# A change to a kernel

A Trainium2 kernel in raw Bass. Each change is traced through the code before it is run; then its result is given, and at the end why.

## The inputs

The reference program's inputs, by name, type and shape:

~~~text
L0_attn_hidden_states: float32 [4, 2048, 256]
L0_attn_Wq: float32 [256, 256]
L0_attn_bq: float32 [256]
L0_attn_Wk: float32 [256, 256]
L0_attn_bk: float32 [256]
L0_attn_Wv: float32 [256, 256]
L0_attn_bv: float32 [256]
L0_attn_Wproj: float32 [16, 256]
L0_attn_log_bandwidth: float32 [16]
L0_ffn_gate_w: float32 [256, 64]
L0_ffn_shared_gate_w: float32 [256, 1]
L0_ffn_shared_gate_up_w: float32 [256, 1024]
L0_ffn_shared_down_w: float32 [512, 256]
L0_ffn_expert_gate_up_w: float32 [64, 256, 256]
L0_ffn_expert_down_w: float32 [64, 128, 256]
~~~

## The kernel

This version passes the check below. Parts that the changes do not touch are left out, as marked.

~~~python
import itertools
import concourse.bass as bass
from concourse import mybir
from contextlib import ExitStack
fp32 = mybir.dt.float32
u32 = mybir.dt.uint32
i32 = mybir.dt.int32
ALU = mybir.AluOpType
ACT = mybir.ActivationFunctionType
AX = mybir.AxisListType
NB, NT, C, H, D = 4, 2048, 256, 16, 16
KB = NT // 128
NE, CAP, TOPK = 64, 128, 8
NI, NS = 128, 512
TOK = NB * NT
NTILE = TOK // 128
NZB = 5
NTB = 10
VW = KB * C + 16
SLOTS = 256
WEIGHTS = {"fst": 10, "fn": 7, "xT": 7, "v": 7, "z": 8, "zT": 3, "cst": 10, "cn": 7, "xst": 10, "hn": 7, "hT": 7, "lg": 4,
           "rm": 15, "re": 8, "sc": 14, "sm": 5, "sg": 4, "gu": 7, "dn": 4, "S": 2}
PARTS = {"S": 1, "xT": 1, "hT": 1, "mT": 1, "zT": 1, "v": 2, "z": 32, "lg": 4, "gu": 2, "dn": 2}
LAG = 3
PLACES = [
# ... lines 26 to 42 left out
def plan():
    return [filled(q, s, s.count("c")) for q, s in enumerate(PLACES)]
# ... lines 45 to 60 left out
def entries():
    o = []
    for q, (kbs, own, slots) in enumerate(plan()):
        for kind, kb, j in slots:
            if kind in ("a", "b"):
                o += [(q, kind, kb, j), (q, kind, kb, j + 1)]
            else:
                o += [(q, "c", kb, j), (q, "m", kb, j)]
    return o
def view(a, offset, dims):
    return bass.AP(a.tensor, a.offset + offset, [list(a.ap[0])] + [list(d) for d in dims])
def rows_at(blk):
    return 13 + 10 * blk
def rest_at(blk):
    return 51 + 49 * blk
def front_at(f, blk):
    return 7 + 100 * (f - 1) + 9 * blk
def z_at(f, tt):
    return front_at(f, 3) + 21 + 11 * tt // 4
def timetable(b):
# ... lines 81 to 84 left out
    if b:
        p = b - 1
        for k in range(4):
# ... lines 88 to 98 left out
            for m in range(4):
                g = r + 19 + 6 * m
                pe += [(g + 3 * up + c, ("gu", p, k, m, up), c) for up in range(2) for c in range(2)]
                ac += [(g + 7, "gu", p, k, m)]
                dv += [(g + 8, "gu", p, k, m)]
            for i in range(4):
                pe += [(r + 46 + 2 * i + h, ("dn", p, k, i), h) for h in range(2)]
                dv += [(r + 51 + 2 * i, "dn", p, k, i)]
    for f in range(1, NB if b == 0 else 0):
        for k in range(4):
            r = front_at(f, k)
# ... lines 110 to 113 left out
            for i in range(2):
                pe += [(r + 13 + 3 * i + t, ("v", f, k, i), t) for t in range(2)]
                dv += [(r + 18 + 3 * i, "v", f, k, i)]
                sy += [(r + 19 + 3 * i, "vs", f, k, i)]
        if f < NB - 1:
            for tt in range(16):
                pe += [(z_at(f, tt) + 2 * c, ("z", f), 2 * tt + c) for c in range(2)]
# ... lines 121 to 125 left out
    if b == 1:
        f = NB - 1
        for h in range(32):
            pe += [(8 + 11 * h // 8, ("z", f), h)]
# ... lines 130 to 132 left out
        sy += [(61, "zq", f)]
    if b == NB - 1:
        sy += [(206 + 2 * k, "a", b, k) for k in range(2)]
    if b + 1 < NB:
        sy += [(212 + 4 * kb + (22 if kb > 7 else 0), "vl", b + 1, kb) for kb in range(KB)]
    for n in range(NZB, NB * H):
        if (n - NZB) // H == b:
            s = 64 * ((n - NZB) % H // 4) + (57, 58, 62, 63)[(n - NZB) % 4]
# ... lines 141 to 145 left out
def bank_uses():
    use, fills = {}, [0] * 8
    def take(unit, k):
        use[unit] = (k, fills[k])
        fills[k] += 1
    ring = 0
# ... lines 152 to 159 left out
    ring = 0
    for b in range(NB):
        for e in timetable(b)[0]:
            if e[2:] in ((), (0,)):
# ... lines 164 to 182 left out
def fused_units():
    return [("M", p, hh, cc, j) for p in range(2) for hh in range(2) for cc in range(2) for j in range(4)]
def front0_order():
    m = fused_units()
    x = [[("xT", 0, k, 0), ("xT", 0, k, 1)] for k in range(4)]
    o = m[0:16] + x[0] + m[16:24] + x[1] + m[24:32] + x[2] + x[3]
    return o + [("bias",), ("z", 0), ("v", 0, 0, 0), ("v", 0, 0, 1), ("zT", 0)] + [("v", 0, k, i) for k in range(1, 4) for i in range(2)]
def gate_units(b, k):
    return [("gu", b, k, m, up) for m in range(4) for up in range(2)]
def tail_first():
    b = NB - 1
    hT = [[(("hT", b, k, c), 4 + c) for c in range(2)] for k in range(4)]
    lg = [(("lg", b, k), (6, 7, 3, 6)[k]) for k in range(4)]
    mT = [(("mT", b, k), (7, 4, 5, 6)[k]) for k in range(4)]
    gate = [(("gu", b, 0, m, 0), (7, 4, 5, 6)[m]) for m in range(4)]
    up = [(("gu", b, 0, m, 1), m) for m in range(4)]
    o = hT[0] + [lg[0], up[0]] + hT[1] + [up[1]] + hT[2] + [lg[1]] + hT[3] + [mT[0], lg[2], mT[1], lg[3], up[2], mT[2], up[3]]
    return o + [mT[3]] + gate
def tail_middle():
    b = NB - 1
    return [(("pv",), 7), (("fs", 0, 0), 5), (("dn", b, 0, 0), 4), (("fs", 0, 1), 6), (("dn", b, 0, 1), 3), (("dn", b, 0, 2), 2),
            (("dn", b, 0, 3), 1)]
def tail_shared():
    b = NB - 1
    o = []
    for k in range(1, 4):
        o += gate_units(b, k) + [("dn", b, k, i) for i in range(4)]
    return o
def shared_in_step(n):
    o = tail_shared()
    return [u for i, u in enumerate(o) if 1 + 60 * i // len(o) == n]
def slots_in_step(n):
    return [(g, i) for g in range(1, 8) for i in range(2) if n == (3 * i if g == 1 else 8 * g - 10 + 4 * i)]
def hits_in_step(n):
    return [(c, i) for c in range(1, 4) for i in range(2) if n == 16 * c - 14 + 4 * i]
def tail_order():
    o = []
    for n in range(-1, NE + 1):
        o += shared_in_step(n) + [("fs", g, i) for g, i in slots_in_step(n)]
    return o
class Pace:
    def __init__(self, entries):
        self.entries, self.at = entries, 0
    def due(self, slot):
        o = []
        while self.at < len(self.entries) and self.entries[self.at][0] <= slot:
            o.append(self.entries[self.at][1:])
            self.at += 1
        return o
class Count:
    def __init__(self):
        self.n = 0
    def up(self, k=1):
        self.n += k
        return self.n
def build(nc, x, Wq, bq, Wk, bk, WvT, bv, WpT, lbw, gates_w, sgu_w, sdn_w, egu_w, edn_w, out):
    with ExitStack() as ctx:
        pe, act, dve, pool, sp = nc.tensor, nc.scalar, nc.vector, nc.gpsimd, nc.sync
        def sb(name, shape, dt=fp32):
            return ctx.enter_context(nc.sbuf_tensor(name, shape, dt))
        def dram(name, shape):
            return nc.dram_tensor(name, shape, fp32, kind="Internal").ap()
        def sem(name):
            return ctx.enter_context(nc.semaphore(name))
        ZQ = dram("zq_rows", (NB, H, H, 128))
        VD = dram("v_rows", (TOK, C))
        MD = dram("fused_w", (16, 128, 1024))
        XH = dram("h_rows", (TOK + 128, C + NE))
        X1 = dram("x1_rows", (TOK, C))
        Y = [dram(f"y_rows{i}", (TOK + 128, C)) for i in range(2)]
        CUM = dram("cum_rows", (NE, NTILE, 128))
        TB = sb("TB", [128, 9 * NT])
        ZB = sb("ZB", [128, 6 * NT])
        V = sb("V", [128, VW])
        ctxn = sb("ctxn", [128, KB, C])
        scr = sb("scr", [128, 4608])
        XF = sb("XF", [128, 2, NT])
# ... lines 260 to 275 left out
        qb = sb("qb", [128, 2])
        nzk = [sb(f"nzk{i}", [128, C]) for i in range(NB)]
        mhalf = sb("mhalf", [128, 4])
        ebase = sb("ebase", [128, 1])
        st6 = [sb(f"st6{i}", [128, 4, 6]) for i in range(5)]
        mv = [sb(f"mv{i}", [128, 4, 2]) for i in range(5)]
        nrs = [sb(f"nrs{i}", [128, 4]) for i in range(4)]
        mrs = sb("mrs", [128, 16 * (NB - 1)])
        nb = [sb(f"nb{i}", [128, 4]) for i in range(4)]
        ve = [sb(f"ve{i}", [128, 4]) for i in range(5)]
# ... lines 286 to 291 left out
        ps = [ctx.enter_context(nc.psum_tensor(f"ps{i}", [128, 512], fp32)) for i in range(8)]
        full = [sem(f"full{k}") for k in range(8)]
        empty = [sem(f"empty{k}") for k in range(8)]
        use, _ = bank_uses()
        quads, E = plan(), entries()
        begin = [[e[0] for e in E].index(q) for q in range(4 * NB)] + [len(E)]
        first_of, first_abs, first_clamp, last_of = {}, {}, {}, {}
        for e, (q, kind, kb, j) in enumerate(E):
# ... lines 300 to 325 left out
        s_xs = sem("s_xs")
# ... lines 327 to 332 left out
        q_cum = [sem(f"q_cum{i}") for i in range(4)]
# ... lines 334 to 348 left out
        BD = view(Z0, 0, [[128, 16], [1, 128]])
        BDsum = view(Z0, 2048, [[1, 128]])
        wqk = [view(Z0, 4096 + 512 * p, [[C, 2], [1, C]]) for p in range(2)]
        def fused_of(tt):
            return view(T0, 1024 * tt, [[512, 2], [1, 512]])
        def fused_piece(unit):
            _, p, hh, cc, j = unit
            return view(T0, 512 * cc + 256 * p + 128 * hh + 32 * j, [[1024, 16], [1, 32]])
        def mbuf(t):
            return view(S0, 1024 * (t % 3), [[512, 2], [1, 512]])
        def mpiece(h):
            return view(S0, 2048 + 512 * (h % 3), [[1, 512]])
        def piece_loads(h):
            return sum(t % 3 == h % 3 for t in range(32)) + h // 3 + 1
        def x_in(b, k):
            if b == 0:
                return view(ctxn[:, 0, 0:1], 1024 * k, [[512, 2], [256, 2], [1, 256]])
            return view(X0, 512 * k, [[NT, 2], [256, 2], [1, 256]])
        def xT_of(b, k):
            return XF[:, :, 512 * k:512 * k + 512]
        def logits(b, k):
            return view(S0, 260 * k if b == last else 3392, [[NE + 1, 4], [1, NE + 1]])
        def rows4(a):
            return [a[:, i, :] for i in range(4)]
        def x_rows(b, k):
            return [x_in(b, k)[:, i // 2, i % 2, :] for i in range(4)]
        last = NB - 1
        def x_of(b, k):
            return view(E0, 1024 * k, [[256, 4], [1, 256]]) if b == last else view(S0, 1024 * (k % 2), [[256, 4], [1, 256]])
        def x1_of(b, k):
            return view(T0, 1024 * k, [[256, 4], [1, 256]]) if b == last else view(S0, 0, [[256, 4], [1, 256]])
        def h_of(b, k):
            return view(T0, 4096 + 1024 * k, [[256, 4], [1, 256]]) if b == last else view(S0, 1024, [[256, 4], [1, 256]])
        def hT_of(b, k):
            return XF[:, :, 512 * k:512 * k + 512] if b == last else view(X0, 1024 * (k % 2), [[512, 2], [1, 512]])
        def before_hT(b, k):
            if b == last:
                return "dn", b - 1, 3, 3
            if k > 1:
                return "gu", b, k - 2, 3, 1
            return ("gu", b - 1, k + 2, 3, 1) if b else ("z", last)
        def act_of(b):
            return view(T0, 4096, [[512, 4], [1, 512]]) if b == last else view(X0, 2048, [[512, 4], [1, 512]])
        def y_rows(b, k):
            if b == last:
                return rows4(view(T0, 1024 * k, [[256, 4], [1, 256]]))
            return [wv_sb[:, 0, :], wv_sb[:, 1, :], view(S0, 3652, [[1, 256]]), view(S0, 3908, [[1, 256]])]
        def y_of(b, k):
            return view(T0, 1024 * k, [[256, 4], [1, 256]])
        def routing(b, k):
            base, o = (T0, 8192 + 1344 * k) if b == last else (S0, 2048)
            b64 = (TB if b == last else scr)[0:NE, 0:1]
            return (view(base, o, [[64, 4], [1, 64]]), view(base, o + 256, [[64, 4], [1, 64]]),
                    view(base, o + 512, [[65, 4], [1, 65]]), view(base, o + 772, [[8, 4], [1, 8]]),
                    view(base, o + 804, [[1, 4]]), view(base, o + 808, [[1, 4]]), view(b64, o + 812, [[1, 512]]))
        def place(e):
            q = E[e][0]
            return 64 * (q % 4) + sum(E[i][1] != "m" for i in range(begin[q], e))
        def negated(q, i):
            return view(H0, 208 * (q % 2) + 64 * i, [[1, 64]])
        def key_column(q, which, i):
            return view(H0, 416 + 36 * (q % 2) + 12 * which + i, [[1, 1]])
        def row_used(o):
            mine = [e for e in range(begin[o // 4], begin[o // 4 + 1]) if E[e][3] == o % 4]
            a = max(e for e in mine if E[e][1] in ("a", "b"))
            m = max(e for e in mine if E[e][1] == "m")
            return [(s_abs, abs_by[a]), (s_bump, bump_by[m])]
        def piece_done(t):
            f, tt = t // 16 + 1, t % 16
            if tt == 15:
                k, m = use["z", f]
                return full[k], m + 1
            return s_zm, 15 * (f - 1) + tt + 1
        def tile_used(e):
            q, _, _, j = E[e]
            if last_of[q, j] == e:
                k, m = use["q", q, j]
                return full[k], m + 1
            return s_used, used_by[e]
        def block_used(b, kb):
            return tile_used(max(e for e in range(begin[4 * b + 3], begin[4 * b + 4]) if E[e][2] == kb))
        def tile(e):
            if e % NTB == 9:
                return ZB[:, 5 * NT:6 * NT]
            return TB[:, (e % NTB) * NT:(e % NTB + 1) * NT]
        def zrow(n):
            return ZB[:, (n % NZB) * NT:(n % NZB + 1) * NT]
        cT4 = [cT[0][:, :], cT[1][:, :], view(wv_sb[:, 0, 0:1], 0, [[1, 512]]), held[:, :]]
        CS = view(ctxn[:, 0, 0:1], 0, [[128, 32], [1, 128]])
# ... lines 438 to 447 left out
        GC = view(E0, 3008, [[128, 4], [1, 128]])
        t2_ = view(E0, 3520, [[128, 4], [1, 128]])
        order = [32 * (g % 2) + 8 * (g // 2) + i for g in range(8) for i in range(8)]
        NX = 6
        AHEAD = NX - 2
        wplace = [view(S0, 1040 + 768 * i, [[1, 768]]) for i in range(4)] + [view(T0, 14720 + 768 * i, [[1, 768]]) for i in range(2)]
        wplace += [view(T0, 6144 + 768 * i, [[1, 768]]) for i in range(2)] + [view(T0, 8192 + 768 * i, [[1, 768]]) for i in range(6)]
        NW = len(wplace)
# ... lines 456 to 462 left out
        WX = 8192
# ... lines 464 to 473 left out
        def chain_of(n):
            return n % 2
        def added_before(n):
            return sum(chain_of(i) == chain_of(n) for i in range(n))
        NF = 5
        NG = NTILE // 4
        NX1 = 9
        NY = 10
        AHEAD_Y = 8
# ... lines 483 to 488 left out
        def sync_program():
# ... lines 490 to 517 left out
            sync_tail()
        def sync_stage(what, b, k=0, i=0):
            if what == "zb":
                n, src_b, g = b, b // H, b % H
# ... lines 522 to 567 left out
            elif what == "a":
                if b == last:
                    for w in row_used(NB * H - 5):
                        sp.wait_ge(*w)
                elif k > 1:
# ... lines 573 to 583 left out
            elif what == "xl":
# ... lines 585 to 589 left out
                sp.dma_start(x1_of(b, k), X1v[4 * b + k]).then_inc(q_xl, 16)
            elif what == "x1":
                sp.wait_ge(s_xs, 4 * b + k + 1)
                sp.dma_start(X1v[4 * b + k], x1_of(b, k) if b == last else x_of(b, k)).then_inc(q_x1[k], 16)
            elif what == "h":
                sp.wait_ge(s_h, 4 * b + k + 1)
                sp.dma_start(XHv[4 * b + k][:, :, 0:C], h_of(b, k)).then_inc(q_h[k], 16)
            elif what == "cum":
                kk, m = use["mT", b, k]
                sp.wait_ge(empty[kk], m + 1)
                sp.dma_start(CUM[:, 16 * b + 4 * k:16 * b + 4 * k + 4, :].rearrange("e i t -> e (i t)"),
                             routing(b, k)[6]).then_inc(q_cum[k], 16)
            elif what == "w2":
                sp.wait_ge(s_wn, 4 * b + k + 1)
                sp.dma_start(XHv[4 * b + k][:, :, C:C + NE], routing(b, k)[0]).then_inc(q_w2[k], 16)
            elif what == "y":
                kk, m = use["dn", b, k, 3]
                sp.wait_ge(empty[kk], m + 1)
                for i in range(2):
                    src = view(y_rows(b, k)[2 * i], 0, [[256, 2], [1, 256]])
                    sp.dma_start(Yv[0][4 * b + k][:, 2 * i:2 * i + 2, :], src).then_inc(q_y, 16)
        def sync_expert(n):
            s = n % NW
            if n >= NW:
                k, m = use["ed", n - NW]
                sp.wait_ge(full[k], m + 1)
            sp.dma_start(wgu[s], egu_w[order[n]].rearrange("(k p) f -> p k f", p=128)).then_inc(q_ew[s], 16)
            sp.dma_start(wdn[s], edn_w[order[n]]).then_inc(q_ew[s], 16)
        def sync_x1(n, done):
            if n == 8:
                for i in range(4):
                    sp.dma_start(x1s[n][i], X1v[n][:, i, :]).then_inc(done, 16)
            else:
                r = x1s[n][0]
                sp.dma_start(view(r, 0, [[256, 4], [1, 256]]), X1v[n]).then_inc(done, 16)
        def sync_cum(h, i, j):
            sp.dma_start(CS[64 * h + i:64 * h + j],
                         CUM[32 * h:32 * h + 32, i:j].rearrange("e i t -> i e t")).then_inc(q_cs, 16)
        def sync_tail():
            b = last
            sp.wait_ge(*tile_used(len(E) - 1))
            for k in range(2, 4):
                sp.dma_start(x_of(b, k), xT_v[b, k]).then_inc(q_a[k], 16)
            sp.wait_ge(q_y, 384)
            for k in range(4):
                sp.wait_ge(q_h[k], 48)
                sp.wait_ge(q_w2[k], 48)
                sp.wait_ge(q_cum[k], 48)
            for n in range(6):
                sync_expert(n)
            sync_stage("x1", b, 0)
            sync_stage("h", b, 0)
            sync_stage("x1", b, 1)
            sync_stage("h", b, 1)
            sync_stage("x1", b, 2)
            sync_stage("x1", b, 3)
            for h in range(2):
                sync_cum(h, 0, 48)
            sync_stage("h", b, 2)
            sync_stage("h", b, 3)
            for k in range(4):
                sync_stage("cum", b, k)
            for k in range(3):
                sp.wait_ge(q_cum[k], 64)
            for h in range(2):
                sync_cum(h, 48, 60)
            sp.wait_ge(q_cum[3], 64)
            for h in range(2):
                sync_cum(h, 60, 64)
            for k in range(4):
                sync_stage("w2", b, k)
            for k in range(4):
                sp.wait_ge(q_x1[k], 64)
                sp.wait_ge(q_h[k], 64)
                for c in range(2):
                    kk, mm = use["hT", b, k, c]
                    sp.wait_ge(full[kk], mm + 1)
            for n in range(6, 8):
                sync_expert(n)
            for k in range(4):
                sp.wait_ge(q_w2[k], 64)
            for n in range(8, NW):
                sync_expert(n)
            for o in range(NB * H - 4, NB * H):
                for w in row_used(o):
                    sp.wait_ge(*w)
            for n in range(NW, NE):
                sync_expert(n)
                if n % 4 == 2 and n // 4 - 4 in range(NX1):
                    sync_x1(n // 4 - 4, q_px)
            sp.wait_ge(s_idx, 16)
            for n in range(NX1, NG):
                k, m = use["ed", 48 + 2 * (n - NX1)]
                sp.wait_ge(full[k], m + 1)
                sync_x1(n, q_px)
            k, m = use["dn", b, 3, 3]
            sp.wait_ge(full[k], m + 1)
            for c in range(2):
# ... lines 688 to 703 left out
        def sync_load(n, c):
            if n >= NY and c == 0:
                sp.wait_ge(q_o[n - NY], 16)
            sp.dma_start(yt[n % NY][c], Yv[c][n]).then_inc(q_f[n % NY], 16)
        def whole(out_, w, moving, start, stop):
            return pe.matmul(out_, w, moving, start=start, stop=stop)
        def columns4(out_, w, moving, start, stop):
            for c in range(4):
                r = slice(32 * c, 32 * c + 32)
                ins = pe.matmul(out_[r, :], w[:, r], moving, start=start, stop=stop)
            return ins
        def flip(unit, src4, c):
            k, m = use[unit]
            for i in range(4):
                ins = pe.transpose(ps[k][:, 128 * i:128 * i + 128], src4[i][:, 128 * c:128 * c + 128], ident[:, :])
            ins.then_inc(full[k], 1)
        def tensor_stage(unit, part=None):
            for p in range(PARTS[unit[0]]) if part is None else (part,):
                tensor_part(unit, p)
# ... lines 723 to 817 left out
        def tensor_quad_out(q, t):
            kk, mm = use["q", q, t]
            k, m = use["qt", q, t]
            pe.wait_ge(empty[kk], mm + 1)
            if m:
                pe.wait_ge(empty[k], m)
            for i in range(4):
                ins = pe.transpose(ps[k][:, 128 * i:128 * i + 128], (cT4[t] if q == 15 else cT[t % 2])[:, 128 * i:128 * i + 128],
                                   ident[:, :])
            ins.then_inc(full[k], 1)
        def tensor_fused(unit):
            k, m = use[unit]
            _, p, hh, cc, j = unit
            if m:
                pe.wait_ge(empty[k], m)
            pe.wait_ge(q_w, 224)
            r = slice(32 * j, 32 * j + 32)
            pe.matmul(ps[k][:, :], wqk[p][r, hh, 128 * cc:128 * cc + 128], BD[r, :, 32 * j:32 * j + 32],
                      start=True, stop=True).then_inc(full[k], 1)
        def tensor_bias():
            k, m = use["bias",]
            pe.wait_ge(empty[k], m)
            pe.wait_ge(s_bds, 1)
            for hh in range(2):
                pe.matmul(ps[k][:, hh:hh + 1], BDsum, bqc[:, hh:hh + 1], start=True, stop=True)
                ins = pe.matmul(ps[k][:, 128 + 128 * hh:256 + 128 * hh], view(bkc[:, hh:hh + 1], 0, [[0, 128]]), BDsum,
                                start=True, stop=True)
            ins.then_inc(full[k], 1)
# ... lines 846 to 859 left out
        def tensor_program():
            for unit in front0_order():
# ... lines 862 to 865 left out
                else:
                    tensor_stage(unit)
            upper = [min(e for e in range(begin[4 * b], begin[4 * b + 4]) if E[e][2] >= 8) for b in range(NB)]
            for b in range(NB):
                pace = Pace(timetable(b)[0])
                if b == 0:
# ... lines 872 to 893 left out
        def tensor_slots(g, i):
            h, c = g % 2, g // 2
            rows_ = slice(64 * h, 64 * h + 64)
            k, m = use["fs", g, i]
            k7, m7 = use["pk", g, i]
            pe.wait_ge(s_hit, 2 * c + i + 1)
            pe.wait_ge(empty[k], m)
            pe.wait_ge(empty[k7], m7)
            pe.wait_ge(s_pick, 1)
            e0 = 32 * h + 8 * c + 4 * i
            for j in range(4):
                e_ = 8 * c + 4 * i + j
                a = pe.matmul(ps[k][:, 128 * j:128 * j + 128], hit[rows_, e_, :], CS[rows_, e_, :], start=True, stop=True)
                d = pe.matmul(ps[7][:, 2 * (e0 + j):2 * (e0 + j) + 2], hit[rows_, e_, :], pick[rows_, :], start=True, stop=True)
            a.then_inc(full[k], 1)
            d.then_inc(full[7], 1)
        def tensor_tail():
            k, m = use["q", 15, 0]
            pe.wait_ge(empty[k], m + 1)
            for i in range(17):
                pe.matmul(ps[k][:, :], ident[:, :], wsgu[:, 0, 0:512], start=True, stop=True)
            for unit, _ in tail_first():
                tensor_stage(unit)
            k, m = use["pv",]
            pe.wait_ge(empty[k], m)
            pe.wait_ge(s_shift, 1)
            pe.wait_ge(q_cs, 96)
            pe.matmul(ps[7][:, 0:32], shift, CS[:, :, 127], start=True, stop=True).then_inc(full[7], 1)
            tensor_slots(0, 0)
            tensor_stage(("dn", last, 0, 0))
            tensor_slots(0, 1)
            for i in range(1, 4):
                tensor_stage(("dn", last, 0, i))
            for n in range(-1, NE + 1):
                if n + 1 < NE:
                    e = n + 1
                    k, m = use["et", e]
                    pe.wait_ge(empty[k], m)
                    pe.wait_ge(q_xe[e % NX], 16 * (e // NX + 1))
                    for c in range(2):
                        ins = pe.transpose(ps[k][:, 128 * c:128 * c + 128], xe[e % NX][:, 128 * c:128 * c + 128], ident[:, :])
                    ins.then_inc(full[k], 1)
                if 0 <= n < NE:
                    k, m = use["eg", n]
                    kk, mm = use["et", n]
                    pe.wait_ge(empty[k], m)
                    pe.wait_ge(empty[kk], mm + 1)
# ... lines 941 to 969 left out
        def scalar_stage(what, b, k=0, m=0):
            if what in ("xT", "hT"):
                bank, u = use[what, b, k, 1]
                act.wait_ge(full[bank], u + 1)
                if what == "hT":
                    kk, mm = use[before_hT(b, k)]
                    act.wait_ge(full[kk], mm + 1)
                dst = (xT_of if what == "xT" else hT_of)(b, k)
                act.activation(dst[:, 1, :], ps[bank][:, :], ACT.Copy).then_inc(empty[bank], 1)
            elif what == "qc":
                bank, u = use["q", 15, k]
                act.wait_ge(full[bank], u + 1)
                if k < 2:
                    kk, mm = use["qt", 14, 2 + k]
                    act.wait_ge(full[kk], mm + 1)
                elif k == 2:
                    act.wait_ge(q_y, 384)
                act.activation(cT4[k], ps[bank][:, :], ACT.Copy).then_inc(empty[bank], 1)
            elif what in ("cn", "hn"):
                act.wait_ge(s_crs if what == "cn" else s_xrs, 4 * b + k + 1)
                src = rows4(ctxn[:, 4 * k:4 * k + 4, :] if what == "cn" else x1_of(b, k))
                dst = src if what == "cn" else rows4(h_of(b, k))
                for i in range(4):
                    ins = act.activation(dst[i], src[i], ACT.Identity, bias=nb[k][:, i:i + 1], scale=rs[k][:, i:i + 1])
                ins.then_inc(s_cn if what == "cn" else s_h, 1)
            elif what == "hT2":
                kk, mm = use[before_hT(b, k)]
                act.wait_ge(full[kk], mm + 1)
                for c in range(2):
                    bank, u = use["hT", b, k, c]
                    act.wait_ge(full[bank], u + 1)
                    act.activation(hT_of(b, k)[:, c, :], ps[bank][:, :], ACT.Copy).then_inc(empty[bank], 1)
            elif what == "ex":
                act.wait_ge(s_e, 4 * b + k + 1)
                E4 = routing(b, k)[2]
                act.activation(E4, E4, ACT.Exp).then_inc(s_ex, 1)
            elif what == "gu":
                bank, u = use["gu", b, k, m, 0]
                act.wait_ge(full[bank], u + 1)
                if k and m == 0:
                    kk, mm = use["dn", b, k - 1, 3]
                    act.wait_ge(full[kk], mm + 1)
                elif m == 0 and b != last:
                    kk, mm = use[("dn", b - 1, 3, 3) if b else ("z", last)]
                    act.wait_ge(full[kk], mm + 1)
                elif m == 0:
                    for i in range(2):
                        act.wait_ge(q_h[i], 64)
                        for c in range(2):
                            kk, mm = use["hT", b, i, c]
                            act.wait_ge(full[kk], mm + 1)
                act.activation(act_of(b)[:, m, :], ps[bank][:, :], ACT.Silu).then_inc(empty[bank], 1)
        def scalar_program():
# ... lines 1023 to 1037 left out
            for unit in front0_order():
                if unit[0] == "xT" and unit[3]:
                    scalar_stage("xT", 0, unit[2])
                elif unit[0] == "M" and unit[4] != 3:
                    k, m = use[unit]
                    act.wait_ge(full[k], m + 1)
                    act.activation(fused_piece(unit), view(ps[k][:, 0:1], 0, [[32, 16], [1, 32]]), ACT.Copy).then_inc(empty[k], 1)
            for b in range(NB):
                pace = Pace(timetable(b)[2])
                act.wait_ge(s_nz, b + 1)
# ... lines 1048 to 1051 left out
                    for w in pace.due(place(e) - 1):
                        scalar_stage(*w)
                    if kind not in ("a", "b"):
                        continue
                    if first_abs[q, j] == e:
                        act.wait_ge(q_zb[head % NZB], 16 * (head // NZB + 1))
                    if e >= NTB:
                        act.wait_ge(*tile_used(e - NTB))
                    elif e < 8:
                        act.wait_ge(q_ms[e // 2], 16)
                    act.activation(tile(e), zrow(head), ACT.Abs, bias=nzk[b][:, kb * H + g:kb * H + g + 1],
                                   scale=1.0).then_inc(s_abs, 1)
                for w in pace.due(SLOTS + 64):
                    scalar_stage(*w)
            scalar_tail()
        def scalar_tail():
            b = last
            for k in range(4):
                scalar_stage("qc", b, k)
            for k in range(3):
                scalar_stage("cn", b, k)
            scalar_stage("hn", b, 0)
            scalar_stage("hT2", b, 0)
            scalar_stage("cn", b, 3)
            scalar_stage("hn", b, 1)
            scalar_stage("hn", b, 2)
            scalar_stage("hT2", b, 1)
            scalar_stage("hn", b, 3)
            scalar_stage("hT2", b, 2)
            scalar_stage("hT2", b, 3)
            for k in range(4):
                scalar_stage("ex", b, k)
            for m in range(4):
                scalar_stage("gu", b, 0, m)
            for n in range(-1, NE + 1):
                if 0 <= n < NE:
                    k, m = use["eg", n]
                    act.wait_ge(full[k], m + 1)
                    if n >= 2:
                        kk, mm = use["ed", n - 2]
                        act.wait_ge(full[kk], mm + 1)
                    act.activation(ae[n % 2], ps[k][:, 0:128], ACT.Silu).then_inc(s_es, 1)
                if n > 0:
                    e = n - 1
                    k, m = use["ed", e]
                    act.wait_ge(full[k], m + 1)
                    if e >= NX:
                        act.wait_ge(q_sc[chain_of(e - NX)], 16 * (added_before(e - NX) + 1))
                    act.activation(ye[e % NX], ps[k][:, 0:256], ACT.Copy,
                                   scale=xe[e % NX][:, C + order[e]:C + order[e] + 1]).then_inc(empty[k], 1)
                if n >= 0:
                    for unit in shared_in_step(n - 1):
                        if unit[0] == "gu" and unit[4] == 0:
                            scalar_stage("gu", b, unit[2], unit[3])
            for n in range(NG):
                act.wait_ge(s_nm, n + 1)
                for i in range(4):
                    k, m = use["ys", n, i // 2]
                    ins = act.activation(yt[n % NY][0][:, i, :], ps[k][:, 256 * (i % 2):256 * (i % 2) + 256], ACT.Identity,
                                         bias=nm[n][:, i:i + 1], scale=rs[n % NF][:, i:i + 1])
                    if i % 2:
                        ins.then_inc(empty[k], 1)
        def vector_stats(s, src4, done, v, half=None):
            rows = (0, 1, 2, 3) if half is None else (2 * half, 2 * half + 1)
            for i in rows:
                ins = dve.bn_stats(st6[s][:, i, :], src4[i])
            ins.then_inc(s_v, 1)
            v.up()
            if half is None:
                vector_moments(s, done, v)
        def vector_moments(s, done, v):
            dve.wait_ge(s_v, v.n)
            for i in range(4):
                ins = dve.bn_aggr(mv[s][:, i, :], st6[s][:, i, :])
            ins.then_inc(done, 1)
        def vector_norm(s, dst4, src4, done, half):
            for i in (2 * half, 2 * half + 1):
                ins = dve.tensor_scalar(dst4[i], src4[i], mv[s][:, i, 0:1], rs[s][:, i:i + 1],
                                        ALU.subtract, ALU.mult)
            if half:
                ins.then_inc(done, 1)
        def vector_both(v, what, b, k):
            vector_stage(v, what, b, k, 0)
            vector_stage(v, what, b, k, 1)
            if what in ("fst", "cst", "xst"):
                vector_stage(v, what, b, k, 2)
        def vector_stage(v, what, b, k=0, i=0):
            if what == "S":
                bank, u = use["S", b]
# ... lines 1141 to 1190 left out
            elif what == "cn":
# ... lines 1192 to 1196 left out
                if i:
                    ins.then_inc(s_xs, 1)
            elif what == "xs":
                if k == 0:
                    dve.wait_ge(*tile_used(len(E) - 1))
                dve.wait_ge(s_cn, k + 1)
                dve.wait_ge(q_a[k], 16 * (b + 1))
                dve.tensor_tensor(x1_of(b, k), x_of(b, k), ctxn[:, 4 * k:4 * k + 4, :], ALU.subtract).then_inc(s_xs, 1)
            elif what == "xst":
                if b == last:
                    dve.wait_ge(s_xs, 4 * b + k + 1)
                else:
                    dve.wait_ge(q_xl, 16 * (4 * b + k + 1))
# ... lines 1210 to 1225 left out
            elif what == "lg":
# ... lines 1227 to 1230 left out
                if b == k == 0:
                    dve.wait_ge(q_zq, 32 * NB)
                    for j in range(2):
                        dve.wait_ge(q_vs[j], 16 * 4 * last)
                dve.tensor_copy(logits(b, k),
                                view(ps[bank][:, 0:1], 0, [[65, 4], [1, 65]])).then_inc(empty[bank], 1)
            elif what == "rm":
# ... lines 1238 to 1240 left out
                if b != last and (b or k):
                    dve.wait_ge(q_w2[(k - 1) % 4], 16 * (b + (k > 0)))
                    dve.wait_ge(q_cum[(k - 1) % 4], 16 * (b + (k > 0)))
                for t in range(4):
                    ins = dve.max(mx[:, t, :], logits(b, k)[:, t, 0:NE])
# ... lines 1246 to 1304 left out
        def vector_quad_copy(q, t):
            bank, u = use["q", q, t]
            dve.wait_ge(full[bank], u + 1)
            if q or t > 1:
                k, m = use["qt", q if t > 1 else q - 1, (t - 2) % 4]
                dve.wait_ge(full[k], m + 1)
            dve.tensor_copy(cT[t % 2][:, :], ps[bank][:, :]).then_inc(empty[bank], 1)
        def vector_quad_scale(q, t):
            bank, u = use["qt", q, t]
            b = q // 4
            dve.wait_ge(full[bank], u + 1)
            if b and q % 4 == 0 and t == 0:
                dve.wait_ge(s_xs, 4 * b)
            dve.tensor_tensor(view(ctxn[:, 0, 0:1], 64 * (q % 4) + 16 * t, [[C, 4], [4 * C, 4], [1, 16]]),
                              view(ps[bank][:, 0:1], 0, [[128, 4], [32, 4], [1, 16]]),
                              view(Sq[q % 2][:, 0:1], 16 * t, [[0, 4], [0, 4], [1, 16]]), ALU.subtract).then_inc(empty[bank], 1)
        def vector_program():
# ... lines 1322 to 1344 left out
            for unit in front0_order():
# ... lines 1346 to 1366 left out
                elif unit[0] == "v":
                    vector_stage(v, *unit)
            for b in range(NB):
                pace = Pace(timetable(b)[1])
                dve.wait_ge(s_nz, b + 1)
                for n in range(begin[4 * b], begin[4 * b + 4]):
# ... lines 1373 to 1380 left out
                    for e in pace.due(place(n)):
                        vector_stage(v, *e)
                    if kind in ("c", "m"):
                        vector_clamp(n)
                    elif kind == "a" or n % 2:
                        T = tile(n) if kind == "a" else view(tile(n - 1), 0, [[1, 2 * NT]])
                        dve.wait_ge(s_abs, abs_by[n])
                        dve.tensor_scalar(T, T, 1.0, 1.0, ALU.min, ALU.subtract).then_inc(s_bump, 1)
                for e in pace.due(SLOTS + 64):
                    vector_stage(v, *e)
            vector_tail(v)
        def vector_clamp(e):
# ... lines 1393 to 1404 left out
            dve.tensor_scalar(tile(e), zrow(head), key_column(q, low, i), key_column(q, low + 1, i),
                              ALU.max, ALU.min).then_inc(s_bump, 1)
        def vector_hits(c, i, v):
            sl = slice(8 * c + 4 * i, 8 * c + 4 * i + 4)
            s4 = view(iof, 0, [[0, 4], [1, 128]])
            end = view(CS[:, sl, 127:128], 0, [[128, 4], [0, 128]])
            dve.tensor_tensor(hit[:, sl, :], s4, view(prev_c, 8 * c + 4 * i, [[1, 4], [0, 128]]), ALU.is_ge)
            dve.wait_ge(s_hit, 2 * c + i)
            dve.tensor_tensor(t2_, s4, end, ALU.is_lt).then_inc(s_v, 1)
            dve.wait_ge(s_v, v.up())
            dve.tensor_tensor(hit[:, sl, :], hit[:, sl, :], t2_, ALU.mult).then_inc(s_hit, 1)
        def vector_slots(g, i, v):
            h, c = g % 2, g // 2
            k, m = use["fs", g, i]
            k7, m7 = use["pk", g, i]
            e0 = 32 * h + 8 * c + 4 * i
            sl = slice(e0, e0 + 4)
            dve.wait_ge(full[k7], m7 + 1)
            dve.tensor_scalar(tf[:, sl], view(ps[7][:, 0:1], 2 * e0 + 1, [[2, 4]]), nsc, sc8, ALU.mult, ALU.add).then_inc(s_v, 1)
            dve.wait_ge(s_v, v.up())
            dve.tensor_tensor(ta[:, sl], view(ps[7][:, 0:1], 2 * e0, [[2, 4]]), tf[:, sl], ALU.add).then_inc(empty[7], 1)
            dve.wait_ge(full[k], m + 1)
            dve.tensor_scalar(GC, view(ps[k][:, 0:1], 0, [[128, 4], [1, 128]]), scol[:, 0:1], None, ALU.is_le).then_inc(empty[k], 1)
            dve.wait_ge(empty[k], m + 1)
            dve.tensor_reduce(off[:, sl], GC, AX.X, ALU.add).then_inc(s_v, 1)
            dve.wait_ge(s_v, v.up())
            dve.tensor_tensor(tf[:, sl], off[:, sl], ta[:, sl], ALU.add).then_inc(s_v, 1)
            dve.wait_ge(s_v, v.up())
            dve.tensor_copy(idx2[:, sl], tf[:, sl]).then_inc(s_idx, 1)
        def vector_gates(v):
            dve.wait_ge(s_ex, 4 * NB)
            dve.tensor_scalar(sg[:, 0:16], view(routing(last, 0)[2][:, 0, 64:65], 0, [[1344, 4], [65, 4]]), 1.0, None,
                              ALU.add).then_inc(s_v, 1)
            dve.wait_ge(s_v, v.up())
            dve.reciprocal(sg[:, 0:16], sg[:, 0:16]).then_inc(s_v, 1)
            v.up()
        def vector_tail(v):
# ... lines 1442 to 1444 left out
            for k in range(3):
                vector_both(v, "cst", b, k)
            vector_stage(v, "xs", b, 0)
            vector_both(v, "xst", b, 0)
            vector_both(v, "cst", b, 3)
            for k in range(1, 4):
                vector_stage(v, "xs", b, k)
                vector_both(v, "xst", b, k)
            for h in range(2):
                dve.tensor_scalar(pick[64 * h:64 * h + 64, 0:1], scol[64 * h:64 * h + 64, :], 128.0,
                                  -8064.0 - 8192.0 * h, ALU.mult, ALU.add)
            dve.memset(pick[:, 1:2], 1.0)
            dve.tensor_scalar(nsc, scol[:, 0:1], -1.0, None, ALU.mult)
            dve.tensor_scalar(sc8, scol[:, 0:1], 8064.0, None, ALU.add).then_inc(s_pick, 1)
            for k in range(4):
                vector_stage(v, "lg", b, k)
                vector_stage(v, "rm", b, k)
                vector_stage(v, "re", b, k)
                if k == 1:
                    vector_stage(v, "sc", b, 0)
            for k in range(1, 4):
                vector_stage(v, "sc", b, k)
            for k in range(3):
                vector_stage(v, "sm", b, k)
            vector_gates(v)
            vector_stage(v, "sm", b, 3)
            for m in range(3):
                vector_stage(v, "gu", b, 0, m)
            k, m = use["pv",]
            dve.wait_ge(full[k], m + 1)
            dve.tensor_copy(prev_c, ps[7][:, 0:32]).then_inc(empty[7], 1)
            dve.wait_ge(empty[7], m + 1)
            dve.wait_ge(s_pick, 1)
            dve.wait_ge(s_iota, 1)
            vector_hits(0, 0, v)
            vector_stage(v, "gu", b, 0, 3)
            vector_hits(0, 1, v)
            for i in range(2):
                vector_slots(0, i, v)
            for i in range(4):
                vector_stage(v, "dn", b, 0, i)
            for n in range(-1, NE + 1):
                if n + 1 < NE:
                    e = n + 1
                    k, m = use["et", e]
                    dve.wait_ge(full[k], m + 1)
                    if e >= 2:
                        kk, mm = use["eg", e - 2]
                        dve.wait_ge(full[kk], mm + 1)
                    dve.tensor_copy(xeT[e % 2], view(ps[k][:, 0:1], 0, [[128, 2], [1, 128]])).then_inc(empty[k], 1)
                if 0 <= n < NE:
                    k, m = use["eg", n]
                    dve.wait_ge(s_es, n + 1)
                    dve.tensor_tensor(ae[n % 2], ae[n % 2], ps[k][:, 128:256], ALU.mult).then_inc(empty[k], 1)
                for c, i in hits_in_step(n):
                    vector_hits(c, i, v)
                for unit in shared_in_step(n - 1):
                    if unit[0] == "dn":
                        vector_stage(v, "dn", b, unit[2], unit[3])
                    elif unit[4]:
                        vector_stage(v, "gu", b, unit[2], unit[3])
                for g, i in slots_in_step(n - 1):
                    vector_slots(g, i, v)
# ... lines 1508 to 1527 left out
        def vector_sums(n, v):
            for h in range(2):
                k, m = use["ys", n, h]
                dve.wait_ge(full[k], m + 1)
            vector_stats(n % NF, [ps[use["ys", n, i // 2][0]][:, 256 * (i % 2):256 * (i % 2) + 256] for i in range(4)], s_omv, v)
        def pool_rstd(s, moments, n, done, p, eps=1e-5):
            pool.wait_ge(moments, n)
            pool.tensor_scalar(ve[s][:, :], view(mv[s][:, 0, 1:2], 0, [[2, 4]]), eps, None, ALU.add).then_inc(s_p, 1)
            pool.wait_ge(s_p, p.up())
            pool.tensor_tensor(rs[s][:, :], ve[s][:, :], mhalf[:, 0:4], ALU.pow).then_inc(done, 1)
        def pool_affine(s, moments, n, done, p, eps=1e-5):
            pool.wait_ge(moments, n)
            pool.tensor_scalar(nb[s][:, :], view(mv[s][:, 0, 0:1], 0, [[2, 4]]), -1.0, None, ALU.mult)
            pool.tensor_scalar(ve[s][:, :], view(mv[s][:, 0, 1:2], 0, [[2, 4]]), eps, None, ALU.add).then_inc(s_p, 1)
            pool.wait_ge(s_p, p.up())
            pool.tensor_tensor(rs[s][:, :], ve[s][:, :], mhalf[:, 0:4], ALU.pow).then_inc(s_p, 1)
            pool.wait_ge(s_p, p.up())
            pool.tensor_tensor(nb[s][:, :], nb[s][:, :], rs[s][:, :], ALU.mult).then_inc(done, 1)
        def pool_minus(s, n, p, eps):
            pool.wait_ge(s_cmv, n + 1)
            pool.tensor_scalar(ve[s][:, :], view(mv[s][:, 0, 1:2], 0, [[2, 4]]), eps, None, ALU.add).then_inc(s_p, 1)
            pool.wait_ge(s_p, p.up())
            pool.tensor_tensor(rs[s][:, :], ve[s][:, :], mhalf[:, 0:4], ALU.pow).then_inc(s_p, 1)
            pool.wait_ge(s_p, p.up())
            pool.tensor_tensor(mrs[:, 4 * n:4 * n + 4], view(mv[s][:, 0, 0:1], 0, [[2, 4]]), rs[s][:, :], ALU.mult)
            pool.tensor_scalar(nrs[s][:, :], rs[s][:, :], -1.0, None, ALU.mult).then_inc(s_crs, 1)
        def pool_route(b, k):
            R4, M4, E4, mx, sm, sg4, cm = routing(b, k)
            if b != last:
                pool.wait_ge(s_e, 4 * b + k + 1)
                pool.tensor_tensor(E4[:, :, 64:65], view(ebase[:, 0:1], 0, [[0, 4], [0, 1]]), E4[:, :, 64:65],
                                   ALU.pow).then_inc(s_eg, 1)
                pool.tensor_tensor(E4[:, :, 0:64], view(ebase[:, 0:1], 0, [[0, 4], [0, 64]]), E4[:, :, 0:64],
                                   ALU.pow).then_inc(s_ex, 1)
            pool.wait_ge(s_ex, 4 * b + k + 1)
            pool.tensor_tensor(R4, E4[:, :, 0:64], M4, ALU.mult).then_inc(s_w0, 1)
        def pool_weights(b, k):
            R4, M4, E4, mx, sm, sg4, cm = routing(b, k)
            pool.wait_ge(s_sm, 4 * b + k + 1)
            pool.tensor_tensor(R4, R4, view(sm, 0, [[1, 4], [0, 64]]), ALU.mult).then_inc(s_wn, 1)
        def pool_program():
# ... lines 1569 to 1585 left out
            pool_keys(1)
            for b in range(NB):
                if b:
                    for k in range(4):
# ... lines 1590 to 1600 left out
                else:
                    for n in range(4, 4 * NB):
                        pool_rstd(n % 4, s_fmv, n + 1, s_frs, p)
                        if n % 4 == 3:
# ... lines 1605 to 1609 left out
            pool_affine(3, s_cmv, 4 * b + 4, s_crs, p, 1e-5 * NT * NT)
            for k in range(1, 4):
                pool_affine(k, s_xmv, 4 * b + k + 1, s_xrs, p)
            pool.wait_ge(s_xs, 4 * NB)
            pool.iota(ioi, pattern=[[1, 128]], base=0, channel_multiplier=0).then_inc(s_p, 1)
            pool.wait_ge(s_p, p.up())
            pool.tensor_copy(iof, ioi).then_inc(s_iota, 1)
            pool.memset(shift, 0.0).then_inc(s_p, 1)
            pool.wait_ge(s_p, p.up())
            pool.affine_select(out=shift, in_=shift, compare_op=ALU.not_equal, fill=1.0, base=1,
                               pattern=[[-1, 128]], channel_multiplier=1).then_inc(s_p, 1)
            pool.wait_ge(s_p, p.up())
            pool.memset(shift[:, 64:65], 0.0).then_inc(s_shift, 1)
            for k in range(4):
                pool_route(b, k)
                pool_weights(b, k)
            for k in range(4):
                pool.wait_ge(q_h[k], 64)
                pool.wait_ge(q_w2[k], 64)
                pool.wait_ge(q_cum[k], 64)
            pool.wait_ge(q_zero, 48)
            for n in range(AHEAD):
                pool_gather(n)
            for n in range(-1, NE + 1):
                if 0 <= n and n + AHEAD < NE:
                    pool_gather(n + AHEAD)
                if n > 1:
                    pool_add(n - 2)
            pool_add(NE - 1)
            for n in range(NG):
                s = n % NF
# ... lines 1641 to 1653 left out
        def pool_keys(q):
            if q == 4 * NB:
                return
            b, own = q // 4, quads[q][0]
# ... lines 1658 to 1675 left out
        def pool_gather(n):
            s = n % NX
            pool.wait_ge(s_idx, 2 * (n // 8) + 1 + n % 8 // 4)
            if n >= NX:
                k, m = use["ed", n - NX]
                pool.wait_ge(empty[k], m + 1)
            pool.indirect_dma_start(xe[s], None, XH, bass.IndirectOffsetOnAxis(
                ap=idx2[:, order[n]:order[n] + 1].bitcast(u32), axis=0)).then_inc(q_xe[s], 16)
# ... lines 1684 to 1702 left out
_A = 'L0_attn_'
_F = 'L0_ffn_'
def kernel(**inputs):
# ... lines 1706 to 1723 left out
    for n, a in lay.items():
        a = _np.ascontiguousarray(a)
        arrays["in_" + n] = a
        args.append(nc.dram_tensor("in_" + n, a.shape, _mybir.dt.from_np(a.dtype), kind="ExternalInput").ap())
    out = nc.dram_tensor("out_0", (4, 2048, 256), _mybir.dt.float32, kind="ExternalOutput").ap()
# ... lines 1729 to 1732 left out
~~~

## The check

Each version is built for the chip and then run in the instruction-level simulator with its race detector on. The run must end, and the outputs must be finite and agree with the reference within bounds. A version can fail by a data race, a semaphore race, a deadlock, NaN or inf, wrong values, a read of memory that it has not written, or a refusal by the build. The simulator fills memory that was never written with NaN and refuses most reads of bytes that still belong to an earlier tile.

## Change 1, to the kernel above

~~~diff
--- before.py
+++ after.py
@@ -200,8 +200,7 @@
     return o + [mT[3]] + gate
 def tail_middle():
     b = NB - 1
-    return [(("pv",), 7), (("fs", 0, 0), 5), (("dn", b, 0, 0), 4), (("fs", 0, 1), 6), (("dn", b, 0, 1), 3), (("dn", b, 0, 2), 2),
-            (("dn", b, 0, 3), 1)]
+    return [(("pv",), 7), (("fs", 0, 0), 5), (("fs", 0, 1), 6), (("dn", b, 0, 0), 4), (("dn", b, 0, 1), 3)]
 def tail_shared():
     b = NB - 1
     o = []
@@ -209,6 +208,8 @@
         o += gate_units(b, k) + [("dn", b, k, i) for i in range(4)]
     return o
 def shared_in_step(n):
+    if n == -1:
+        return [("dn", NB - 1, 0, i) for i in (2, 3)]
     o = tail_shared()
     return [u for i, u in enumerate(o) if 1 + 60 * i // len(o) == n]
 def slots_in_step(n):
@@ -622,8 +623,8 @@
             else:
                 r = x1s[n][0]
                 sp.dma_start(view(r, 0, [[256, 4], [1, 256]]), X1v[n]).then_inc(done, 16)
-        def sync_cum(h, i, j):
-            sp.dma_start(CS[64 * h + i:64 * h + j],
+        def sync_cum(eng, h, i, j):
+            eng.dma_start(CS[64 * h + i:64 * h + j],
                          CUM[32 * h:32 * h + 32, i:j].rearrange("e i t -> i e t")).then_inc(q_cs, 16)
         def sync_tail():
             b = last
@@ -637,27 +638,17 @@
                 sp.wait_ge(q_cum[k], 48)
             for n in range(6):
                 sync_expert(n)
-            sync_stage("x1", b, 0)
             sync_stage("h", b, 0)
-            sync_stage("x1", b, 1)
+            sp.wait_ge(s_xs, 4 * NB)
+            for h in range(2):
+                sync_cum(sp, h, 0, 48)
             sync_stage("h", b, 1)
-            sync_stage("x1", b, 2)
-            sync_stage("x1", b, 3)
-            for h in range(2):
-                sync_cum(h, 0, 48)
             sync_stage("h", b, 2)
             sync_stage("h", b, 3)
             for k in range(4):
-                sync_stage("cum", b, k)
-            for k in range(3):
-                sp.wait_ge(q_cum[k], 64)
-            for h in range(2):
-                sync_cum(h, 48, 60)
-            sp.wait_ge(q_cum[3], 64)
-            for h in range(2):
-                sync_cum(h, 60, 64)
+                sync_stage("w2", b, k)
             for k in range(4):
-                sync_stage("w2", b, k)
+                sync_stage("x1", b, k)
             for k in range(4):
                 sp.wait_ge(q_x1[k], 64)
                 sp.wait_ge(q_h[k], 64)
@@ -920,9 +911,8 @@
             pe.wait_ge(q_cs, 96)
             pe.matmul(ps[7][:, 0:32], shift, CS[:, :, 127], start=True, stop=True).then_inc(full[7], 1)
             tensor_slots(0, 0)
-            tensor_stage(("dn", last, 0, 0))
             tensor_slots(0, 1)
-            for i in range(1, 4):
+            for i in range(2):
                 tensor_stage(("dn", last, 0, i))
             for n in range(-1, NE + 1):
                 if n + 1 < NE:
@@ -1064,6 +1054,12 @@
                 for w in pace.due(SLOTS + 64):
                     scalar_stage(*w)
             scalar_tail()
+        def scalar_counts(k):
+            kk, m = use["mT", last, k]
+            act.wait_ge(empty[kk], m + 1)
+            act.wait_ge(s_xs, 4 * NB)
+            act.dma_start(CUM[:, 16 * last + 4 * k:16 * last + 4 * k + 4, :].rearrange("e i t -> e (i t)"),
+                          routing(last, k)[6]).then_inc(q_cum[k], 16)
         def scalar_tail():
             b = last
             for k in range(4):
@@ -1079,8 +1075,20 @@
             scalar_stage("hn", b, 3)
             scalar_stage("hT2", b, 2)
             scalar_stage("hT2", b, 3)
-            for k in range(4):
-                scalar_stage("ex", b, k)
+            scalar_stage("ex", b, 0)
+            scalar_stage("ex", b, 1)
+            scalar_counts(0)
+            scalar_stage("ex", b, 2)
+            scalar_stage("ex", b, 3)
+            for k in range(1, 4):
+                scalar_counts(k)
+            for k in range(3):
+                act.wait_ge(q_cum[k], 64)
+            for h in range(2):
+                sync_cum(act, h, 48, 60)
+            act.wait_ge(q_cum[3], 64)
+            for h in range(2):
+                sync_cum(act, h, 60, 64)
             for m in range(4):
                 scalar_stage("gu", b, 0, m)
             for n in range(-1, NE + 1):
@@ -1468,7 +1476,7 @@
                 vector_stage(v, "sm", b, k)
             vector_gates(v)
             vector_stage(v, "sm", b, 3)
-            for m in range(3):
+            for m in range(4):
                 vector_stage(v, "gu", b, 0, m)
             k, m = use["pv",]
             dve.wait_ge(full[k], m + 1)
@@ -1476,12 +1484,11 @@
             dve.wait_ge(empty[7], m + 1)
             dve.wait_ge(s_pick, 1)
             dve.wait_ge(s_iota, 1)
-            vector_hits(0, 0, v)
-            vector_stage(v, "gu", b, 0, 3)
-            vector_hits(0, 1, v)
+            for i in range(2):
+                vector_hits(0, i, v)
             for i in range(2):
                 vector_slots(0, i, v)
-            for i in range(4):
+            for i in range(2):
                 vector_stage(v, "dn", b, 0, i)
             for n in range(-1, NE + 1):
                 if n + 1 < NE:
@@ -1622,6 +1629,7 @@
             pool.memset(shift[:, 64:65], 0.0).then_inc(s_shift, 1)
             for k in range(4):
                 pool_route(b, k)
+            for k in range(4):
                 pool_weights(b, k)
             for k in range(4):
                 pool.wait_ge(q_h[k], 64)
~~~

### Trace

1. The diff in order.
 - `tail_middle` reorders units: banks `pv` 7, `fs 0,0` 5, `fs 0,1` 6, `dn` 0 and 1 in banks 4 and 3.
 - `shared_in_step(-1)` now yields `dn` 2 and 3.
 - `sync_cum` takes an engine.
 - `sync_tail` loses the `cum` stages and the CS loads 48..64. It moves `x1` behind `w2`, and adds a wait on `s_xs` before CS 0..48.
 - `tensor_tail` issues both slots, then two `dn`.
 - `scalar_counts` is new: Activation issues the CUM stores (`q_cum`).
 - `scalar_tail` interleaves these with `ex`, then issues the CS loads (`q_cs`).
 - `vector_tail` runs four `gu`, both hits, and two `dn`.
 - Pool runs all routes, then all weights.

2. CS memory. `CS = view(ctxn[:, 0, 0:1], 0, [[128, 32], [1, 128]])` covers 4096 elements, all of `ctxn` (16*256). Could a CS load land before `xs` has read `ctxn`? The last reader is `dve.tensor_tensor(x1_of(b, k), x_of(b, k), ctxn[...]).then_inc(s_xs, 1)`, which brings `s_xs` to 16 at k=3. SP waits `s_xs, 4 * NB` = 16 before CS 0..48, and Activation waits the same in `scalar_counts`. Both loads come after the last read.

3. CS data. Columns 48..60 need tiles 48+4k for k=0..2, and 60..64 need k=3. Activation waits `q_cum[k]` 64 for k=0..2 before the first pair and `q_cum[3]` 64 before the second. Each `q_cum[k]` gets 16 per batch, so 64 is the full total of four stores. Columns 0..48 need totals of 48, and SP waits for 48 on all four. `q_cs` receives 2+2+2 DMAs, 96, and PE waits 96, the full total; it does not matter that two engines issue them.

4. Source of the CUM store. `routing(last, k)[6]` lies at TB offset 8192+1344k+812, and is guarded by `empty[kk] >= m+1` for the `mT` bank, as the removed `cum` stage did. The engine may issue it: per the Trainium skill's DMA page, DMAs issued from ACT are HWDGE, and the copy is plain.

5. Deadlock on Activation. `scalar_counts(0)` sits after `ex` 1 and waits for `mT` 0. DVE issues `sc` 0 after `re` 1; `re` comes before the `ex` stages that follow it in demand, and PE issues `mT` 0 after `hT` 3, which Activation has already emptied. `ex` 2 and 3 need `s_e` from DVE `re` 2 and 3, and DVE reaches them without needing `gu`. `scalar_counts(1..3)` then need `sc` 1..3, also ahead of `sm`. Nothing in this printed chain waits for Activation's later `gu`.

6. Deadlock on Pool and SP. Pool's `pool_route(3)` needs `s_ex` 16, now before `pool_weights(0)`. DVE `sm` 0 needs Pool's route results, and `vector_gates` needs `s_ex` 16; Activation gives all `ex` before its CS waits. SP's `w2` waits `s_wn`, then `x1` waits `s_xs`, already 16. Activation's `gu` m=0 waits `q_h[0]` and `q_h[1]` at 64, issued by SP before `w2`. No cycle.

7. DVE and PE order. Both run slots before the `dn` group; `tail_middle` lists the same order. `dn` 2 and 3 are handled by DVE at n=0 through `shared_in_step(n - 1)`; Activation filters on `gu`. The PE lines that serve shared units, and the bank assignment in `bank_uses`, are left out. The `dn` stage that overwrites T0 where late `x1` stores read is left out too, so no claim is made on it.

8. `q_cum` now has two issuers. Batches 0..2 are stored by `sync_stage("cum")` on SP; batch 3 is stored by Activation. SP holds `sp.wait_ge(q_cum[k], 48)` in `sync_tail`. Can Activation's increment of 16 arrive while the batch 2 store has not finished, so that 48 is met by the wrong one? Before the change both the wait and the last store sat in SP's order, so the increment always followed the wait.

9. Look for an order into Activation for k=0..2. DVE's `rm` for b=2 waits `q_cum[(k - 1) % 4]` at `16 * (b + (k > 0))`: k=1 waits `q_cum[0]` 48, k=2 waits `q_cum[1]` 48, k=3 waits `q_cum[2]` 48. DVE later frees `mT` of the last batch, which Activation waits for. So those stores have finished before Activation's store.

10. For k=3, `rm` with b=2, k=0 waits `q_cum[3]` only at 32. The wait for 48 would come at b=3, k=0, but the condition `b != last` drops it. The printed wait at 48 on `q_cum[3]` is SP's alone. Does anything SP issues after it reach Activation before `scalar_counts(3)`? After that wait SP issues experts, `h`, CS 0..48, `w2`, `x1`. Activation's waits before `scalar_counts(3)` are `full` of `q` and `hT`, `s_crs`, `s_xrs`, `s_e`, `empty` of `mT`, `s_xs`, and `q_y` 384. `q_h` 64 is waited only in `gu`, later. The `q_a` loads for k=2 and 3 are issued before SP's `q_cum` waits.

11. Does `q_y` 384 help? It shows that y stores were completed, and those are issued by SP possibly after the batch 2 `cum` store. The DMA page of the Trainium skill states that completion is not FIFO per issuing engine, and that two DMAs sharing one semaphore in flight can meet a wait with each other's increments. On those two statements alone, `q_y` is not shown to prove that the `cum` store landed. The buffers differ as well (`scr` for batch 2, TB for the last), so no reuse of one buffer by both stores orders them.

12. Consequence if nothing orders them: `q_cum[3]` may pass 48 with partial counts of both stores, after which SP reads CUM 0..48 although the batch 2 store may be unfinished. It would then be a wait that different increments can meet. Left-out DVE lines in `vector_tail` or the routing stages might hold a wait that orders it.

13. Weighing. CS over `ctxn`, the waits around `q_cs`, and the engine orders close. The likely remaining fault is the unordered increment of `q_cum[3]` against SP's wait at 48, present on every schedule as a missing order, so the race detector is expected to report a semaphore race first.

Verdict before the run: it fails with a semaphore race (chance of passing: 36 in 100).

### Result

The version failed with a data race.

~~~text
RaceCondition: Single-core race (core 0)
WRITE(TB) without proper synchronization with prior op READ(TB) that updates q_cum0 to 64, but this WRITE only waited on q_cum0 >= 48. Both are SDMA packets (numbered per (queue, engine) ring, over the whole run, in the order their producers registered them): prior is packets on HWDGE queue of Activation (qActDynamicHW) engines 0,1,2,3,4,5,6,7,8,9,10,11,12,13,14,15 (#10 on engine 0); current is packets on HWDGE queue of SP (qSPDynamicHW) engines 0,1,2,3,4,5,6,7,8,9,10,11,12,13,14,15 (#408 on engine 0): different DMA queues, and nothing but a waited semaphore orders packets across queues. Remed [cut]
Prior Instruction I-15474 : ACT DMACopy wait:S[s_xs]>=16 out=[dt.float32@cum_rows_set+6144:[[8192, 64], [1, 512]]] in=[dt.float32@TB_set+9004:[[18432, 64], [1, 512]]] queue=qActDynamicHW mode=Copy oob_is_err=True cce_op=AluOpType.bypass single_packet=False ant_dge_precooked=False  update:S[q_cum0]+=16
Current Instruction I-1137 :  SP DMACopy out=[dt.float32@TB_set+8960:[[18432, 128], [256, 2], [1, 256]]] in=[dt.float32@in_egu_w_set+2162688:[[256, 128], [32768, 2], [1, 256]]] queue=qSPDynamicHW mode=Copy oob_is_err=True cce_op=AluOpType.bypass single_packet=False ant_dge_precooked=True  update:S[q_ew9]+=16
~~~

## Trying a fix

The prior READ is Activation's `scalar_counts(0)` store: TB 9004 is 8192 + 812, and 512 words reach 9515. The WRITE is SP's `wgu[9]` load at 8192 + 768 = 8960, two blocks of 256, so they overlap. The change dropped SP's `q_cum` waits at 64 with its `cum` stages; its last wait is 48. Experts 8 to 13 cover 8192 to 12799, so the stores at 10348 and 11692 are exposed too. SP needs 64 on `q_cum` before expert 8; the `q_w2` loop there is the latest place covering them all. The message is cut after "Remed". Moving the stores also left the order of the increment of `q_cum[3]` in doubt (steps 10 to 12); a wait for 48 in `scalar_counts` puts it after the counted increments.

~~~diff
--- before.py
+++ after.py
@@ -660,4 +660,5 @@
             for k in range(4):
                 sp.wait_ge(q_w2[k], 64)
+                sp.wait_ge(q_cum[k], 64)
             for n in range(8, NW):
                 sync_expert(n)
@@ -1056,4 +1057,5 @@
             scalar_tail()
         def scalar_counts(k):
+            act.wait_ge(q_cum[k], 48)
             kk, m = use["mT", last, k]
             act.wait_ge(empty[kk], m + 1)
~~~

SP now waits for every last-batch CUM store before it overwrites their sources, and each Activation increment follows the three that SP's 48 counts. No cycle appears: the stores need DVE and Activation work that does not wait for expert 8, and the 48 comes from SP stores issued earlier. The main risk is the later `x1` stores: a left-out `dn` stage may overwrite T0 without waiting for `q_x1`, a fault that this one could have hidden. Chance of passing: 73 in 100.

The patched version passed the check.

The run confirms that SP's new wait at 64 cures the fault; the version was not run on a chip. "SP needs 64 on `q_cum` before expert 8" asks too much: expert 8 ends at 8959, so before expert 9 suffices, and `q_cum[3]` guards nothing in that range. The wait at 48 in `scalar_counts` was not tested alone. It rests partly on left-out lines and adds order that no run showed was needed.

## Why change 1 failed

The deciding rule, from the Trainium skill's DMA page and the message, is: nothing orders DMAs on different HWDGE queues except a wait for the full semaphore count. Before the change, the removed waits at 64 stood on SP itself, ahead of the loads from expert 6 on. SP's later waits on `q_x1`, `q_h`, `hT` and `q_w2` do not imply it. A chip has no order here either: weights could replace counts before they are stored.

The trace in hindsight. Step 4 went wrong. It closed the store's source with "guarded by `empty[kk] >= m+1`". That wait shows that the counts were written; it says nothing of who overwrites them while the DMA reads. Step 1 listed the removed `cum` stages and CS loads but not the SP waits on `q_cum` at 64 that went with them, and step 6 followed SP's later order only for cycles. The printed `wplace` list, `routing` and `for n in range(8, NW):` give the overlap by arithmetic, if T0 is taken as the start of TB; the line that defines T0 is left out, and the message's two offsets agree with that reading.

Steps 8 to 13 forecast a semaphore race on `q_cum[3]`, which no run reported. The patched version adds a wait at 48 before Activation's store, so its pass does not settle whether left-out lines already gave that order. "Present on every schedule" was unfounded: step 12 allowed for an unseen wait, yet step 13 dropped that condition. Step 10's list of Activation's waits is also incomplete: it leaves out the `full` waits on `qt` 14 in `qc` and on `dn` of the batch before in `hT2`.

To carry over. When a DMA and the waits on its completion move to another issuing engine, list every later write to the moved DMA's source bytes, and check that each is still issued only after a wait for the full count, made by its own engine or by one whose later signal that engine waits for.
